# Layer-0 ring release gathered behind the Vector engine's row sums, with a small copy added in the layer-norm moments stage

A Trainium2 kernel in raw Bass, reviewed for correctness before it was run.

## The reference

~~~python
import numpy as np
import jax
import jax.numpy as jnp
def _softmax(x, axis=-1):
    return jax.nn.softmax(x, axis=axis)
def _gelu(x):
    return jax.nn.gelu(x, approximate=True)
def _silu(x):
    return jax.nn.silu(x)
def _sigmoid(x):
    return jax.nn.sigmoid(x)
def _layernorm(x, axis=-1, eps=1e-5):
    m = jnp.mean(x, axis=axis, keepdims=True)
    v = jnp.var(x, axis=axis, keepdims=True)
    return (x - m) / jnp.sqrt(v + eps)
def _scatter_add(tgt, idx, src, axis=0):
    return tgt.at[idx].add(src)
def _segment_sum(src, seg, n):
    return jax.ops.segment_sum(src, seg, n)
kernel_name = 'mk_adj_resnorm_d4_adj_128_875174'
def setup_inputs(seed: int = 0):
    np.random.seed(seed)
    _w = jnp.asarray
    def _rec_inputs():
        import jax
        import jax.numpy as jnp
        _gk = jax.random.key(seed)
        x = -0.000929 + 1 * jax.random.normal(jax.random.fold_in(_gk, 1), (8192, 128), jnp.float32)
        _a = jax.random.bernoulli(jax.random.fold_in(_gk, 2), 0.000976562, (8192, 8192))
        _a = jnp.logical_or(_a, jnp.eye(8192, dtype=bool))
        _af = _a.astype(jnp.float32)
        _af = _af * jax.random.uniform(jax.random.fold_in(_gk, 3), (8192, 8192), jnp.float32, 0.05, 1)
        adj = _af
        return x, adj
    x, adj = _rec_inputs()
    def _L0_gnn_setup():
        import jax, jax.numpy as jnp
        import numpy as np
        N = 8192
        H = 128
        key = jax.random.key(seed)
        k_x, k_A, k_W = jax.random.split(key, 3)
        x = jax.random.normal(k_x, (N, H), dtype=jnp.float32)
        A = jax.random.uniform(k_A, (N, N), dtype=jnp.float32)
        alpha = jnp.array([0.5], dtype=jnp.float32)
        bound = 1.0 / np.sqrt(H)
        W = jax.random.uniform(k_W, (H, H), dtype=jnp.float32, minval=-bound, maxval=bound)
        b = jnp.zeros((H,), dtype=jnp.float32)
        t = jnp.zeros((1,), dtype=jnp.float32)
        return {'t': t, 'x': x, 'A': A, 'alpha': alpha, 'W': W, 'b': b}
    _L0_gnn_all = _L0_gnn_setup()
    _L0_gnn_in = {k: v for k, v in _L0_gnn_all.items() if k in ('t', 'alpha', 'W', 'b', )}
    del _L0_gnn_all
    def _L1_gnn_setup():
        import jax, jax.numpy as jnp
        import numpy as np
        N, E, D = (8192, 8192, 128)
        key = jax.random.key(seed)
        k1, k2 = jax.random.split(key)
        X = jax.random.normal(k1, (N, D), dtype=jnp.float32)
        H = jax.random.uniform(k2, (N, E), dtype=jnp.float32)
        return {'X': X, 'H': H}
    _L1_gnn_all = _L1_gnn_setup()
    _L1_gnn_in = {k: v for k, v in _L1_gnn_all.items() if k in ()}
    del _L1_gnn_all
    def _L2_gnn_setup():
        import jax, jax.numpy as jnp
        import numpy as np
        N_NODES = 8192
        IN_FEATURES = 128
        OUT_FEATURES = 128
        key = jax.random.key(seed)
        k_x, k_adj, k_w, k_b = jax.random.split(key, 4)
        x = jax.random.normal(k_x, (N_NODES, IN_FEATURES), dtype=jnp.float32)
        adj = jax.random.uniform(k_adj, (N_NODES, N_NODES), dtype=jnp.float32)
        bound = 1.0 / np.sqrt(IN_FEATURES)
        W = jax.random.uniform(k_w, (OUT_FEATURES, IN_FEATURES), dtype=jnp.float32, minval=-bound, maxval=bound)
        b = jax.random.uniform(k_b, (OUT_FEATURES,), dtype=jnp.float32, minval=-bound, maxval=bound)
        return {'x': x, 'adj': adj, 'W': W, 'b': b}
    _L2_gnn_all = _L2_gnn_setup()
    _L2_gnn_in = {k: v for k, v in _L2_gnn_all.items() if k in ('W', 'b', )}
    del _L2_gnn_all
    def _L3_gnn_setup():
        import jax, jax.numpy as jnp
        import numpy as np
        N = 8192
        F_IN = 128
        F_OUT = 128
        key = jax.random.key(seed)
        k1, k2, k3, k4, k5 = jax.random.split(key, 5)
        x = jax.random.normal(k1, (N, F_IN), dtype=jnp.float32)
        adj = jax.random.uniform(k2, (N, N), dtype=jnp.float32)
        kernel = jax.random.normal(k3, (F_IN, F_OUT), dtype=jnp.float32) * 0.05
        bias = jax.random.normal(k4, (F_OUT,), dtype=jnp.float32) * 0.05
        beta = jax.random.uniform(k5, (N,), dtype=jnp.float32)
        return {'x': x, 'adj': adj, 'kernel': kernel, 'bias': bias, 'beta': beta}
    _L3_gnn_all = _L3_gnn_setup()
    _L3_gnn_in = {k: v for k, v in _L3_gnn_all.items() if k in ('kernel', 'bias', 'beta', )}
    del _L3_gnn_all
    return {
        "x": x,
        "adj": adj,
        "L0_gnn_t": _L0_gnn_in["t"],
        "L0_gnn_alpha": _L0_gnn_in["alpha"],
        "L0_gnn_W": _L0_gnn_in["W"],
        "L0_gnn_b": _L0_gnn_in["b"],
        "L2_gnn_W": _L2_gnn_in["W"],
        "L2_gnn_b": _L2_gnn_in["b"],
        "L3_gnn_kernel": _L3_gnn_in["kernel"],
        "L3_gnn_bias": _L3_gnn_in["bias"],
        "L3_gnn_beta": _L3_gnn_in["beta"],
    }
def reference(x, adj, L0_gnn_t, L0_gnn_alpha, L0_gnn_W, L0_gnn_b, L2_gnn_W, L2_gnn_b, L3_gnn_kernel, L3_gnn_bias, L3_gnn_beta):
    import jax
    import jax.numpy as jnp
    def _L0_gnn_ref(t, x, A, alpha, W, b):
        import jax, jax.numpy as jnp
        import numpy as np
        N = 8192
        H = 128
        a = alpha[0]
        A_prime = a * A
        diag = jnp.diagonal(A_prime) + (1.0 - a)
        A_prime = A_prime.at[jnp.arange(N), jnp.arange(N)].set(diag)
        out_degree = A_prime.sum(axis=1)
        inv_deg = jnp.where(out_degree == 0.0, 0.0, 1.0 / out_degree)
        x = inv_deg[:, None] * A_prime @ x
        x = x @ W.T + b
        return jax.nn.relu(x)
    def _L1_gnn_ref(X, H):
        import jax, jax.numpy as jnp
        import numpy as np
        N, E, D = (8192, 8192, 128)
        msg = jnp.matmul(H.T, X)
        inv_deg = 1.0 / H.sum(axis=0)
        inv_deg = jnp.where(jnp.isinf(inv_deg), 0.0, inv_deg)
        return msg * inv_deg[:, None]
    def _L2_gnn_ref(x, adj, W, b):
        import jax, jax.numpy as jnp
        import numpy as np
        N_NODES = 8192
        IN_FEATURES = 128
        OUT_FEATURES = 128
        rowsum = adj.sum(axis=1) + 1e-08
        d_inv_sqrt = rowsum ** (-0.5)
        adj_norm = d_inv_sqrt[:, None] * adj * d_inv_sqrt[None, :]
        out = adj_norm @ x
        out = out @ W.T + b
        return out
    def _L3_gnn_ref(x, adj, kernel, bias, beta):
        import jax, jax.numpy as jnp
        import numpy as np
        N = 8192
        F_IN = 128
        F_OUT = 128
        inv_deg = 1.0 / (jnp.sum(adj, axis=1) + beta)
        agg = adj @ x + beta[:, None] * x
        out = inv_deg[:, None] * agg @ kernel + bias
        return out
    x = _layernorm(x + _L0_gnn_ref(L0_gnn_t, x, adj, L0_gnn_alpha, L0_gnn_W, L0_gnn_b), axis=-1)
    x = _layernorm(x + _L1_gnn_ref(x, adj), axis=-1)
    x = _layernorm(x + _L2_gnn_ref(x, adj, L2_gnn_W, L2_gnn_b), axis=-1)
    x = _layernorm(x + _L3_gnn_ref(x, adj, L3_gnn_kernel, L3_gnn_bias, L3_gnn_beta), axis=-1)
    return x
_drawn_inputs = setup_inputs
def setup_inputs(seed=0):
    import zlib
    import numpy as np
    out = dict(_drawn_inputs(seed))
    spreads = {'L0_gnn_b': (0.0, 0.1)}
    factors = {}
    for name, (base, spread) in spreads.items():
        noise = np.random.default_rng([zlib.crc32(name.encode()), seed]).standard_normal(out[name].shape)
        drawn = base * np.exp(spread * noise) if base else spread * noise
        out[name] = jnp.asarray(drawn.astype(out[name].dtype))
    for name, factor in factors.items():
        out[name] = (out[name] * factor).astype(out[name].dtype)
    return out
~~~

## The kernel before

This version passed the check below.

~~~python
import concourse.bass as bass
from concourse import mybir
from contextlib import ExitStack
P = 128
EPS = 1e-5
def build(nc: bass.Bass, x_in, adj, alpha, W0, b0, W2, b2, K3, b3, beta, out, x_plain):
    F32, F32R = mybir.dt.float32, mybir.dt.float32r
    ALU, ACT, AX = mybir.AluOpType, mybir.ActivationFunctionType, mybir.AxisListType
    N, F = x_in.shape
    BLOCKS = N // P
    BLOCK_ROWS = 4
    SUPER = BLOCK_ROWS * P
    SUPERS = N // SUPER
    CHUNK = 512
    GROUPS = N // CHUNK
    PER_CHUNK = CHUNK // P
    WIDE = 1024
    WIDES = N // WIDE
    RING = 4
    BANKS = 4
    LAG = 2
    HALVES = WIDE // 512
    DIAGONAL_AT = BLOCKS - 4
    FACTORS_AT = 44
    LOADS = {0: RING, 1: RING + SUPERS * GROUPS}
    LOADS[2] = LOADS[1] + WIDES * BLOCKS // 2
    LOADS[3] = LOADS[2] + SUPERS * GROUPS
    TURN = {0: 0, 2: SUPERS * BLOCKS, 3: 2 * SUPERS * BLOCKS}
    ctx = ExitStack()
    with ctx:
        def sb(name, shape, dt=F32):
            return ctx.enter_context(nc.sbuf_tensor(name, shape, dt))
        def sem(name):
            return ctx.enter_context(nc.semaphore(name))
        x_high = [sb(f"x_high{i}", [P, BLOCKS, F], F32R) for i in range(2)]
        x_low = [sb(f"x_low{i}", [P, BLOCKS, F], F32R) for i in range(2)]
        ring = sb("ring", [P, RING, BLOCK_ROWS, CHUNK])
        parts = sb("parts", [P, BANKS, 2, 512], F32R)
        acc_sb = sb("acc_sb", [P, WIDE])
        w_nat = acc_sb[:, 0:2 * F].rearrange("p (w f) -> p w f", w=2)
        beta_rows = acc_sb[0:BLOCKS, 2 * F:2 * F + P]
        x_res = sb("x_res", [P, 2, BLOCK_ROWS, F])
        u = sb("u", [P, BLOCK_ROWS, F])
        x_new = sb("x_new", [P, BLOCK_ROWS, F])
        diag = sb("diag", [P, BLOCK_ROWS, P])
        identity = sb("identity", [P, P])
        diag0 = sb("diag0", [P, P])
        w_mov = sb("w_mov", [P, 3, F])
        bias = sb("bias", [P, 3, F])
        a_bc = sb("a_bc", [P, 1])
        one_minus_a = sb("one_minus_a", [P, 1])
        beta_col = sb("beta_col", [P, BLOCKS])
        row_parts = sb("row_parts", [P, 2, GROUPS, SUPERS])
        row_acc = sb("row_acc", [P, 2, CHUNK])
        row_sum = sb("row_sum", [P, BLOCKS])
        col_parts = sb("col_parts", [P, BLOCKS, SUPERS])
        col_sum = sb("col_sum", [P, BLOCKS])
        col_factor = sb("col_factor", [P, BLOCKS])
        degree3 = sb("degree3", [P, BLOCKS])
        d_half = sb("d_half", [P, BLOCKS])
        small = row_acc[:].rearrange("p a (k b) -> p (a k) b", b=BLOCKS)
        deg = sb("deg", [P, 5, BLOCK_ROWS])
        stats = sb("stats", [P, BLOCK_ROWS, 6])
        moments = sb("moments", [P, BLOCK_ROWS, 2])
        var = sb("var", [P, BLOCK_ROWS])
        sd = sb("sd", [P, BLOCK_ROWS])
        rs = sb("rs", [P, BLOCK_ROWS])
        rt = sb("rt", [P, 4, BLOCK_ROWS])
        psum = ctx.enter_context(nc.psum_tensor("psum", [P, 8, 512], F32))
        ACC, Y, JUNK = 4, 5, 6
        arrived = [sem(f"arrived{i}") for i in range(RING)]
        const_in = sem("const_in")
        made = sem("made")
        setup_pe = sem("setup_pe")
        setup_dve = sem("setup_dve")
        x0_high_ready = sem("x0_high_ready")
        x0_ready = sem("x0_ready")
        transposed = sem("transposed")
        high_ready = sem("high_ready")
        low_ready = sem("low_ready")
        products = sem("products")
        acc_copied = sem("acc_copied")
        y_ready = sem("y_ready")
        y_used = sem("y_used")
        res_in = [sem("res_in0"), sem("res_in1")]
        res_used = sem("res_used")
        diag_ready = sem("diag_ready")
        wide_high = sem("wide_high")
        wide_low = sem("wide_low")
        wide_products = sem("wide_products")
        wide_copied = sem("wide_copied")
        rows_act = sem("rows_act")
        rows_dve = sem("rows_dve")
        rows_pool = sem("rows_pool")
        rows_done = sem("rows_done")
        deg_steps = sem("deg_steps")
        stats_ready = sem("stats_ready")
        moments_ready = sem("moments_ready")
        var_ready = sem("var_ready")
        sd_ready = sem("sd_ready")
        root_steps = sem("root_steps")
        new_ready = sem("new_ready")
        scaled_ready = sem("scaled_ready")
        split_high = sem("split_high")
        split_done = sem("split_done")
        stored = sem("stored")
        factors = sem("factors")
        factor_root = sem("factor_root")
        DEG_STEPS, ROOT_STEPS = 6, 5
        def unit(layer, t):
            return layer * SUPERS + t
        def turned(layer, s):
            return TURN[layer] // BLOCKS + s
        def slot_count(layer, g, per, s):
            return (s * (per // RING) + (LOADS[layer] + g) // RING + 1) * 16
        def res_value(layer, pair, parity):
            before = {0: 0, 1: SUPERS * (1 - parity), 2: SUPERS * 3 // 2, 3: SUPERS * 5 // 2}[layer]
            return (before + pair + 1) * 16
        (SUMS, DEGREE, DEGREE2, SCALE, RESIDUAL, STATS, MOMENTS, VARIANCE, ROOT, ROOT2, NORM, TIMES_D,
         LOW) = range(13)
        def stage_at(start, spacing, block):
            stage, rest = divmod(block - start, spacing)
            return stage if rest == 0 and 0 <= stage <= LOW else None
        ALONE, PAIR_ROWS, PAIR_WIDE = (8, 2), ((4, 1), (20, 1)), ((4, 2), (34, 2))
        def stages(block, pending, wide):
            if pending is None:
                return
            layer, t, pair = pending
            if layer != 1:
                stage = stage_at(*ALONE, block)
                if stage is not None:
                    yield layer, t, 0, t, stage
                return
            for parity in range(2):
                stage = stage_at(*(PAIR_WIDE if wide else PAIR_ROWS)[parity], block)
                if stage is not None:
                    yield layer, t + parity, parity, pair, stage
        adj_chunks = adj.rearrange("(s r p) c -> s p r c", r=BLOCK_ROWS, p=P)
        adj_wides = adj.rearrange("(k r p) (q c) -> k q p r c", r=2, p=P, c=WIDE)
        x_in_quarters = x_in.rearrange("(q b p) f -> q p b f", q=RING, p=P)
        x_units = [x.rearrange("(t b p) f -> t p b f", b=BLOCK_ROWS, p=P) for x in (x_in, *x_plain, out)]
        block = ctx.enter_context(nc.Block())
        @block.sync
        def _(sp):
            def store(layer, t):
                sp.wait_ge(new_ready, unit(layer, t) + 1)
                sp.dma_start(x_units[layer + 1][t], x_new[:]).then_inc(stored, 16)
            def superblock(layer, s, pending):
                start = isinstance(s, int)
                for g in range(GROUPS):
                    n = LOADS[layer] + g
                    if start and g < RING and layer == 0:
                        sp.wait_ge(x0_ready, g + 1)
                    elif start and g < RING and layer == 2:
                        sp.wait_ge(wide_low, WIDES * BLOCKS - 2 * (RING - g - 1))
                    else:
                        sp.wait_ge(transposed, TURN[layer] + s * BLOCKS + (g - RING + 1) * PER_CHUNK)
                        if layer == 0:
                            sp.wait_ge(rows_act, s * GROUPS + g - RING + 1)
                            sp.wait_ge(rows_dve, s * GROUPS + g - RING + 1)
                            last = g - RING + 1 if g < RING else max(g - RING, 1)
                            sp.wait_ge(rows_pool, s * (GROUPS - 1) + last)
                    sp.dma_start(ring[:, n % RING], adj_chunks[s, :, :, g * CHUNK:(g + 1) * CHUNK])\
                        .then_inc(arrived[n % RING], 16)
                    if g == 8 and pending and pending[0] == 1:
                        store(1, SUPERS - 2)
                    if g == 13:
                        if pending:
                            layer_before, t, _ = pending
                            store(layer_before, SUPERS - 1 if layer_before == 1 else t)
                        if layer >= 2 and start:
                            sp.wait_ge(stored, 16 * unit(layer, 0))
                            if layer == 2:
                                sp.wait_ge(y_used, unit(2, 0))
                        if layer != 0 or not start:
                            sp.wait_ge(res_used, turned(layer, s))
                        sp.dma_start(x_res[:, 0], x_units[layer][s]).then_inc(res_in[0], 16)
            def wide_load(q, k):
                n = LOADS[1] + k
                if isinstance(q, int) and k < RING:
                    last = SUPERS * GROUPS - RING + k + 1
                    sp.wait_ge(transposed, last * PER_CHUNK)
                    sp.wait_ge(rows_act, last)
                    sp.wait_ge(rows_dve, last)
                    sp.wait_ge(rows_pool, last - SUPERS)
                else:
                    sp.wait_ge(wide_low, q * BLOCKS + 2 * (k - RING + 1))
                sp.dma_start(ring[:, n % RING].rearrange("p r c -> p (r c)").rearrange("p (r c) -> p r c", r=2),
                             adj_wides[k, q]).then_inc(arrived[n % RING], 16)
            def load_pair(q):
                for parity in range(2):
                    if isinstance(q, int):
                        sp.wait_ge(res_used, SUPERS)
                    else:
                        sp.wait_ge(y_used, unit(1, 2 * q - 1 + parity))
                    sp.dma_start(x_res[:, parity], x_units[1][2 * q + parity]).then_inc(res_in[parity], 16)
            for q in range(RING):
                sp.dma_start(ring[:, q].rearrange("p r c -> p (r c)").rearrange("p (b f) -> p b f", f=F),
                             x_in_quarters[q]).then_inc(arrived[q], 16)
            for to, of in ((a_bc[:], alpha.partition_broadcast(P)), (bias[:, 0], b0.partition_broadcast(P)),
                           (bias[:, 1], b2.partition_broadcast(P)), (bias[:, 2], b3.partition_broadcast(P)),
                           (w_nat[:, 0], W0), (w_nat[:, 1], W2), (w_mov[:, 2], K3),
                           (beta_rows, beta.rearrange("(b p) -> b p", p=P))):
                sp.dma_start(to, of).then_inc(const_in, 16)
            superblock(0, 0, None)
            with sp.Fori(1, SUPERS) as s:
                superblock(0, s, (0, s - 1, None))
            for k in range(BLOCKS // 2):
                wide_load(0, k)
                if k == 24:
                    store(0, SUPERS - 1)
                    sp.wait_ge(stored, 16 * SUPERS)
                    load_pair(0)
            with sp.Fori(1, WIDES) as q:
                for k in range(BLOCKS // 2):
                    wide_load(q, k)
                    if k == 20:
                        store(1, 2 * q - 2)
                store(1, 2 * q - 1)
                load_pair(q)
            superblock(2, 0, (1, SUPERS - 2, None))
            with sp.Fori(1, SUPERS) as s:
                superblock(2, s, (2, s - 1, None))
            superblock(3, 0, (2, SUPERS - 1, None))
            with sp.Fori(1, SUPERS) as s:
                superblock(3, s, (3, s - 1, None))
            store(3, SUPERS - 1)
            sp.wait_ge(stored, 16 * 4 * SUPERS)
        @block.tensor
        def _(pe):
            def turn(layer, s, c):
                g = c // PER_CHUNK
                n = LOADS[layer] + g
                if c % PER_CHUNK == 0:
                    pe.wait_ge(arrived[n % RING], slot_count(layer, g, GROUPS, s))
                if layer == 2 and c == 0 and isinstance(s, int):
                    pe.wait_ge(wide_copied, WIDES)
                if TURN[layer] + c >= BANKS or not isinstance(s, int):
                    pe.wait_ge(low_ready, TURN[layer] + s * BLOCKS + c - BANKS + 1)
                at = (c % PER_CHUNK) * P
                for r in range(BLOCK_ROWS):
                    last = nc.tensor.transpose(psum[:, c % BANKS, r * P:(r + 1) * P],
                                               ring[:, n % RING, r, at:at + P], identity[:])
                last.then_inc(transposed, 1)
            def multiply(layer, s, c):
                high, low, i = x_high[layer % 2], x_low[layer % 2], c % BANKS
                if c == 0 and not (layer == 0 and isinstance(s, int)):
                    pe.wait_ge(acc_copied, turned(layer, s))
                if isinstance(s, int) and s == 0:
                    if layer == 0 and c % (BLOCKS // RING) == 0:
                        pe.wait_ge(x0_ready, c // (BLOCKS // RING) + 1)
                    if layer != 0 and c % BLOCK_ROWS == 0:
                        pe.wait_ge(split_done, unit(layer - 1, c // BLOCK_ROWS) + 1)
                pe.wait_ge(low_ready, TURN[layer] + s * BLOCKS + c + 1)
                if c == DIAGONAL_AT and layer != 2:
                    pe.wait_ge(res_in[0], res_value(layer, s, 0))
                    if layer == 3:
                        pe.wait_ge(diag_ready, s + 1)
                    for r in range(BLOCK_ROWS):
                        nc.tensor.matmul(psum[:, ACC, r * P:(r + 1) * P], x_res[:, 0, r],
                                         diag0[:] if layer == 0 else diag[:, r], start=False, stop=False,
                                         skip_group_check=True)
                nc.tensor.matmul(psum[:, ACC], high[:, c], parts[:, i, 0], start=(c == 0), stop=False)
                nc.tensor.matmul(psum[:, ACC], high[:, c], parts[:, i, 1], start=False, stop=False)
                nc.tensor.matmul(psum[:, ACC], low[:, c], parts[:, i, 0], start=False, stop=(c == BLOCKS - 1))\
                    .then_inc(products, 1)
            def project(layer, t):
                pe.wait_ge(acc_copied, turned(layer, t) + 1)
                if layer != 0 or not isinstance(t, int) or t > 0:
                    pe.wait_ge(y_used, unit(layer, t))
                for r in range(BLOCK_ROWS):
                    last = nc.tensor.matmul(psum[:, Y, r * P:(r + 1) * P], acc_sb[:, r * P:(r + 1) * P],
                                            w_mov[:, {0: 0, 2: 1, 3: 2}[layer]], start=True, stop=True)
                last.then_inc(y_ready, 1)
            def turn_back(q):
                pe.wait_ge(wide_copied, q + 1)
                for parity in range(2):
                    pe.wait_ge(y_used, unit(1, 2 * q - 1 + parity))
                    for r in range(BLOCK_ROWS):
                        at = parity * SUPER + r * P
                        last = nc.tensor.transpose(psum[:, Y + parity, r * P:(r + 1) * P],
                                                   acc_sb[:, at:at + P], identity[:])
                    last.then_inc(y_ready, 1)
            def superblock(layer, s, first, pending):
                for c in range(BLOCKS):
                    turn(layer, s, c)
                    if c >= LAG:
                        multiply(layer, s, c - LAG)
                    elif not first:
                        multiply(layer, s - 1, BLOCKS + c - LAG)
                    if c == 5 and pending:
                        if pending[0] == 1:
                            turn_back(WIDES - 1)
                        else:
                            project(*pending)
            def row_layer(layer, pending):
                superblock(layer, 0, True, pending)
                with pe.Fori(1, SUPERS) as s:
                    superblock(layer, s, False, (layer, s - 1))
                for c in range(BLOCKS - LAG, BLOCKS):
                    multiply(layer, SUPERS - 1, c)
            def wide_block(q, b):
                i, first = 2 * (b % 2), isinstance(q, int)
                if b == 0 and first:
                    pe.wait_ge(low_ready, SUPERS * BLOCKS)
                elif b == 0:
                    pe.wait_ge(wide_copied, q)
                if b % BLOCK_ROWS == 0 and first:
                    pe.wait_ge(split_done, b // BLOCK_ROWS + 1)
                pe.wait_ge(wide_low, q * BLOCKS + b + 1)
                for h in range(HALVES):
                    nc.tensor.matmul(psum[:, h], x_high[1][:, b], parts[:, i + h, 0], start=(b == 0), stop=False)
                    nc.tensor.matmul(psum[:, h], x_high[1][:, b], parts[:, i + h, 1], start=False, stop=False)
                for h in range(HALVES):
                    last = nc.tensor.matmul(psum[:, h], x_low[1][:, b], parts[:, i + h, 0], start=False,
                                            stop=(b == BLOCKS - 1))
                last.then_inc(wide_products, 1)
            pe.wait_ge(made, 2)
            pe.wait_ge(const_in, 16 * 8)
            nc.tensor.transpose(psum[:, Y, 0:P], w_nat[:, 0], identity[:])
            nc.tensor.transpose(psum[:, Y, P:2 * P], w_nat[:, 1], identity[:])
            nc.tensor.transpose(psum[:, Y, 2 * P:2 * P + BLOCKS], beta_rows, identity[0:BLOCKS, 0:BLOCKS])\
                .then_inc(setup_pe, 1)
            pe.wait_ge(setup_dve, 5)
            row_layer(0, None)
            for b in range(BLOCKS):
                wide_block(0, b)
                if b == 2:
                    project(0, SUPERS - 1)
            with pe.Fori(1, WIDES) as q:
                for b in range(BLOCKS):
                    wide_block(q, b)
                    if b == 2:
                        turn_back(q - 1)
            row_layer(2, (1, None))
            row_layer(3, (2, SUPERS - 1))
            project(3, SUPERS - 1)
        def wide_tile(n, b):
            at = (b % 2) * WIDE
            return ring[:, n % RING].rearrange("p r c -> p (r c)")[:, at:at + WIDE]\
                .rearrange("p (h c) -> p h c", h=HALVES)
        @block.scalar
        def _(act):
            def high_part(layer, s, c):
                i, n = c % BANKS, TURN[layer] + c
                act.wait_ge(transposed, n + s * BLOCKS + 1)
                if layer == 2 and isinstance(s, int) and c < BANKS:
                    act.wait_ge(wide_products, WIDES * BLOCKS)
                elif n >= BANKS or not isinstance(s, int):
                    act.wait_ge(products, n + s * BLOCKS - BANKS + 1)
                sums = {"accum_out": col_parts[:, c, bass.ds(s, 1)]} if layer == 0 else {}
                nc.scalar.activation(parts[:, i, 0], psum[:, i], ACT.Copy, **sums).then_inc(high_ready, 1)
            def row_sums(s, g):
                n = LOADS[0] + g
                act.wait_ge(arrived[n % RING], slot_count(0, g, GROUPS, s))
                if g >= 2 or not isinstance(s, int):
                    act.wait_ge(rows_act, s * GROUPS + g - 1)
                nc.scalar.activation(psum[:, JUNK + g % 2], ring[:, n % RING, 0], ACT.Copy,
                                     accum_out=row_parts[:, 0, g, bass.ds(s, 1)]).then_inc(rows_act, 1)
            def copy_acc(layer, t):
                act.wait_ge(products, TURN[layer] + (t + 1) * BLOCKS)
                if layer != 0 or not isinstance(t, int):
                    act.wait_ge(y_ready, unit(layer, t))
                nc.scalar.activation(acc_sb[:, 0:SUPER], psum[:, ACC], ACT.Copy).then_inc(acc_copied, 1)
            def root(layer, t):
                act.wait_ge(var_ready, unit(layer, t) + 1)
                nc.scalar.activation(sd[:], var[:], ACT.Sqrt).then_inc(sd_ready, 1)
            def split(layer, t):
                if layer == 1:
                    act.wait_ge(scaled_ready, t + 1)
                else:
                    act.wait_ge(new_ready, unit(layer, t) + 1)
                nc.scalar.activation(x_high[(layer + 1) % 2][:, bass.ds(t * BLOCK_ROWS, BLOCK_ROWS), :],
                                     (u if layer == 1 else x_new)[:], ACT.Copy).then_inc(split_high, 1)
            def close(block, pending, wide):
                for layer, t, _, _, stage in stages(block - 1, pending, wide):
                    if stage == VARIANCE:
                        root(layer, t)
                    if stage == TIMES_D and layer != 3:
                        split(layer, t)
            def superblock(layer, s, pending):
                for c in range(BLOCKS):
                    high_part(layer, s, c)
                    if layer == 0 and c % PER_CHUNK == 2:
                        row_sums(s, c // PER_CHUNK)
                    if c == LAG and pending and pending[0] == layer:
                        copy_acc(layer, pending[1])
                    close(c, pending, False)
            def wide_high_part(q, b):
                k, i = b // 2, 2 * (b % 2)
                n = LOADS[1] + k
                if b % 2 == 0:
                    act.wait_ge(arrived[n % RING], slot_count(1, k, BLOCKS // 2, q))
                if b < 2 and isinstance(q, int):
                    act.wait_ge(products, SUPERS * BLOCKS)
                else:
                    act.wait_ge(wide_products, q * BLOCKS + b - 1)
                nc.scalar.activation(parts[:, i:i + 2, 0], wide_tile(n, b), ACT.Copy).then_inc(wide_high, 1)
            def copy_wide(q):
                act.wait_ge(wide_products, (q + 1) * BLOCKS)
                act.wait_ge(y_ready, unit(1, 2 * q))
                for h in range(HALVES):
                    last = nc.scalar.activation(acc_sb[:, h * 512:(h + 1) * 512], psum[:, h], ACT.Copy)
                last.then_inc(wide_copied, 1)
            act.wait_ge(const_in, 16 * 8)
            for q in range(RING):
                act.wait_ge(arrived[q], 16)
                to = x_high[0][:, q * (BLOCKS // RING):(q + 1) * (BLOCKS // RING)].rearrange("p b f -> p (b f)")
                nc.scalar.activation(to, ring[:, q].rearrange("p r c -> p (r c)"), ACT.Identity, scale=a_bc[:])\
                    .then_inc(x0_high_ready, 1)
            superblock(0, 0, None)
            with act.Fori(1, SUPERS) as s:
                superblock(0, s, (0, s - 1, None))
            copy_acc(0, SUPERS - 1)
            for b in range(BLOCKS):
                wide_high_part(0, b)
                close(b, (0, SUPERS - 1, None), True)
                if b == FACTORS_AT + 2:
                    act.wait_ge(factors, 7)
                    nc.scalar.activation(small[:, 1], small[:, 0], ACT.Sqrt).then_inc(factor_root, 1)
            with act.Fori(1, WIDES) as q:
                for b in range(BLOCKS):
                    wide_high_part(q, b)
                    if b == 0:
                        copy_wide(q - 1)
                    close(b, (1, 2 * q - 2, None), True)
            copy_wide(WIDES - 1)
            superblock(2, 0, (1, SUPERS - 2, None))
            with act.Fori(1, SUPERS) as s:
                superblock(2, s, (2, s - 1, None))
            copy_acc(2, SUPERS - 1)
            superblock(3, 0, (2, SUPERS - 1, None))
            with act.Fori(1, SUPERS) as s:
                superblock(3, s, (3, s - 1, None))
            copy_acc(3, SUPERS - 1)
            root(3, SUPERS - 1)
        @block.vector
        def _(dve):
            def low_part(layer, s, c):
                i = c % BANKS
                dve.wait_ge(high_ready, TURN[layer] + s * BLOCKS + c + 1)
                nc.vector.tensor_tensor(parts[:, i, 1], psum[:, i], parts[:, i, 0].bitcast(F32), ALU.subtract)\
                    .then_inc(low_ready, 1)
            def row_sums(s, g):
                n = LOADS[0] + g
                dve.wait_ge(arrived[n % RING], slot_count(0, g, GROUPS, s))
                nc.vector.tensor_reduce(row_parts[:, 1, g, bass.ds(s, 1)], ring[:, n % RING, 1], AX.X, ALU.add)\
                    .then_inc(rows_dve, 1)
            def rows(tensor, t):
                return tensor[:, bass.ds(t * BLOCK_ROWS, BLOCK_ROWS)]
            def unit_row_sums(t):
                dve.wait_ge(rows_act, (t + 1) * GROUPS)
                dve.wait_ge(rows_dve, (t + 1) * GROUPS)
                nc.vector.tensor_reduce(row_sum[:, bass.ds(t * BLOCK_ROWS, 2)],
                                        row_parts[:, :, :, bass.ds(t, 1)].rearrange("p r g a -> p r (g a)"),
                                        AX.X, ALU.add)
                dve.wait_ge(rows_pool, (t + 1) * (GROUPS - 1))
                nc.vector.tensor_reduce(row_sum[:, bass.ds(t * BLOCK_ROWS + 2, 2)], row_acc[:], AX.X, ALU.add)\
                    .then_inc(rows_done, 1)
            def degree(t, second):
                def after(k):
                    dve.wait_ge(deg_steps, t * DEG_STEPS + k)
                if not second:
                    dve.wait_ge(rows_done, t + 1)
                    nc.vector.tensor_scalar(deg[:, 0], rows(row_sum, t), a_bc[:], one_minus_a[:], ALU.mult, ALU.add)\
                        .then_inc(deg_steps, 1)
                    after(1)
                    nc.vector.tensor_scalar(deg[:, 1], deg[:, 0], 0.0, None, ALU.is_equal).then_inc(deg_steps, 1)
                    after(2)
                    nc.vector.tensor_tensor(deg[:, 2], deg[:, 0], deg[:, 1], ALU.add).then_inc(deg_steps, 1)
                    return
                after(3)
                nc.vector.reciprocal(deg[:, 0], deg[:, 2]).then_inc(deg_steps, 1)
                nc.vector.tensor_scalar(deg[:, 4], deg[:, 1], -1.0, 1.0, ALU.mult, ALU.add).then_inc(deg_steps, 1)
                after(5)
                nc.vector.tensor_tensor(deg[:, 3], deg[:, 0], deg[:, 4], ALU.mult).then_inc(deg_steps, 1)
            def scale(layer, t, parity, pair):
                dve.wait_ge(y_ready, unit(layer, t) + 1)
                if layer == 0:
                    dve.wait_ge(deg_steps, (t + 1) * DEG_STEPS)
                    by = deg[:, 3]
                elif layer == 2:
                    by = rows(d_half, t)
                    if isinstance(t, int) and t == 0:
                        dve.wait_ge(split_done, unit(2, 0))
                else:
                    by = rows(col_factor if layer == 1 else degree3, t)
                if layer == 1:
                    dve.wait_ge(res_in[parity], res_value(1, pair, parity))
                    dve.wait_ge(split_done, unit(1, t))
                for r in range(BLOCK_ROWS):
                    plus = x_res[:, parity, r] if layer == 1 else bias[:, {0: 0, 2: 1, 3: 2}[layer]]
                    last = nc.vector.scalar_tensor_tensor(u[:, r], psum[:, Y + parity, r * P:(r + 1) * P],
                                                          by[:, r:r + 1], plus, ALU.mult, ALU.add)
                last.then_inc(y_used, 1)
            def residual(layer, t):
                dve.wait_ge(y_used, unit(layer, t) + 1)
                dve.wait_ge(res_in[0], res_value(layer, t, 0))
                if layer == 0:
                    done = nc.vector.scalar_tensor_tensor(u[:], u[:], 0.0, x_res[:, 0], ALU.max, ALU.add)
                else:
                    done = nc.vector.tensor_tensor(u[:], u[:], x_res[:, 0], ALU.add)
                done.then_inc(res_used, 1)
            def close(block, pending, wide):
                for layer, t, parity, pair, stage in stages(block, pending, wide):
                    close_stage(layer, t, parity, pair, stage)
            def close_stage(layer, t, parity, pair, stage):
                    n = unit(layer, t)
                    if stage == SUMS and layer == 0:
                        unit_row_sums(t)
                    if stage == DEGREE and layer == 0:
                        degree(t, False)
                    if stage == DEGREE2 and layer == 0:
                        degree(t, True)
                    if stage == SCALE:
                        scale(layer, t, parity, pair)
                    if stage == RESIDUAL and layer != 1:
                        residual(layer, t)
                    if stage == STATS:
                        if layer == 1:
                            dve.wait_ge(y_used, n + 1)
                        else:
                            dve.wait_ge(res_used, turned(layer, t) + 1)
                        for r in range(BLOCK_ROWS):
                            last = nc.vector.bn_stats(stats[:, r], u[:, r])
                        last.then_inc(stats_ready, 1)
                    if stage == MOMENTS:
                        dve.wait_ge(stats_ready, n + 1)
                        for r in range(BLOCK_ROWS):
                            last = nc.vector.bn_aggr(moments[:, r], stats[:, r])
                        last.then_inc(moments_ready, 1)
                    if stage == VARIANCE:
                        dve.wait_ge(moments_ready, n + 1)
                        nc.vector.tensor_scalar(var[:], moments[:, :, 1], EPS, None, ALU.add).then_inc(var_ready, 1)
                    if stage == ROOT:
                        dve.wait_ge(sd_ready, n + 1)
                        nc.vector.reciprocal(rs[:], sd[:]).then_inc(root_steps, 1)
                        dve.wait_ge(root_steps, n * ROOT_STEPS + 1)
                        nc.vector.tensor_tensor(rt[:, 0], var[:], rs[:], ALU.mult).then_inc(root_steps, 1)
                        dve.wait_ge(root_steps, n * ROOT_STEPS + 2)
                        nc.vector.tensor_tensor(rt[:, 1], rt[:, 0], rs[:], ALU.mult).then_inc(root_steps, 1)
                    if stage == ROOT2:
                        dve.wait_ge(root_steps, n * ROOT_STEPS + 3)
                        nc.vector.tensor_scalar(rt[:, 2], rt[:, 1], -0.5, 1.5, ALU.mult, ALU.add)\
                            .then_inc(root_steps, 1)
                        dve.wait_ge(root_steps, n * ROOT_STEPS + 4)
                        nc.vector.tensor_tensor(rt[:, 3], rt[:, 2], rs[:], ALU.mult).then_inc(root_steps, 1)
                    if stage == NORM:
                        dve.wait_ge(root_steps, (n + 1) * ROOT_STEPS)
                        if not (layer == 0 and isinstance(t, int) and t == 0):
                            dve.wait_ge(stored, 16 * n)
                            dve.wait_ge(split_done, min_split(layer, t))
                        for r in range(BLOCK_ROWS):
                            last = nc.vector.tensor_scalar(x_new[:, r], u[:, r], moments[:, r, 0:1],
                                                           rt[:, 3, r:r + 1], ALU.subtract, ALU.mult)
                        last.then_inc(new_ready, 1)
                    if stage == TIMES_D and layer == 1:
                        dve.wait_ge(new_ready, n + 1)
                        by = rows(d_half, t)
                        for r in range(BLOCK_ROWS):
                            last = nc.vector.tensor_scalar(u[:, r], x_new[:, r], by[:, r:r + 1], None,
                                                           ALU.mult)
                        last.then_inc(scaled_ready, 1)
                    if stage == LOW and layer != 3:
                        dve.wait_ge(split_high, n + 1)
                        span = bass.ds(t * BLOCK_ROWS, BLOCK_ROWS)
                        nc.vector.tensor_tensor(x_low[(layer + 1) % 2][:, span, :],
                                                (u if layer == 1 else x_new)[:],
                                                x_high[(layer + 1) % 2][:, span, :].bitcast(F32), ALU.subtract)\
                            .then_inc(split_done, 1)
            def min_split(layer, t):
                return unit(3, 0) if layer == 3 else unit(layer, t)
            def diagonal(s):
                dve.wait_ge(products, TURN[3] + s * BLOCKS)
                for r in range(BLOCK_ROWS):
                    last = nc.vector.tensor_scalar(diag[:, r], identity[:],
                                                   rows(beta_col, s)[:, r:r + 1], None, ALU.mult)
                last.then_inc(diag_ready, 1)
            def superblock(layer, s, pending):
                for c in range(BLOCKS):
                    low_part(layer, s, c)
                    if layer == 0 and c % PER_CHUNK == 2:
                        row_sums(s, c // PER_CHUNK)
                    if layer == 3 and c == 40:
                        diagonal(s)
                    close(c, pending, False)
            def wide_low_part(q, b):
                i, n = 2 * (b % 2), LOADS[1] + b // 2
                dve.wait_ge(wide_high, q * BLOCKS + b + 1)
                nc.vector.tensor_tensor(parts[:, i:i + 2, 1], wide_tile(n, b), parts[:, i:i + 2, 0].bitcast(F32),
                                        ALU.subtract).then_inc(wide_low, 1)
            def layer_factors(part):
                def after(k):
                    dve.wait_ge(factors, k)
                if part == 0:
                    nc.vector.tensor_reduce(col_sum[:], col_parts[:], AX.X, ALU.add).then_inc(factors, 1)
                    after(1)
                    nc.vector.tensor_scalar(small[:, 2], col_sum[:], 0.0, None, ALU.is_equal).then_inc(factors, 1)
                    after(2)
                    nc.vector.tensor_tensor(small[:, 3], col_sum[:], small[:, 2], ALU.add).then_inc(factors, 1)
                    after(3)
                    nc.vector.reciprocal(small[:, 4], small[:, 3]).then_inc(factors, 1)
                    nc.vector.tensor_scalar(small[:, 5], small[:, 2], -1.0, 1.0, ALU.mult, ALU.add)\
                        .then_inc(factors, 1)
                    after(5)
                    nc.vector.tensor_tensor(col_factor[:], small[:, 4], small[:, 5], ALU.mult).then_inc(factors, 1)
                    nc.vector.tensor_scalar(small[:, 0], row_sum[:], 1e-8, None, ALU.add).then_inc(factors, 1)
                if part == 1:
                    nc.vector.tensor_tensor(small[:, 6], row_sum[:], beta_col[:], ALU.add).then_inc(factors, 1)
                    after(8)
                    nc.vector.reciprocal(degree3[:], small[:, 6]).then_inc(factors, 1)
                    dve.wait_ge(factor_root, 1)
                    nc.vector.reciprocal(small[:, 7], small[:, 1]).then_inc(factors, 1)
                    after(10)
                    nc.vector.tensor_tensor(small[:, 8], small[:, 0], small[:, 7], ALU.mult).then_inc(factors, 1)
                    after(11)
                    nc.vector.tensor_tensor(small[:, 9], small[:, 8], small[:, 7], ALU.mult).then_inc(factors, 1)
                    after(12)
                    nc.vector.tensor_scalar(small[:, 10], small[:, 9], -0.5, 1.5, ALU.mult, ALU.add)\
                        .then_inc(factors, 1)
                    after(13)
                    nc.vector.tensor_tensor(d_half[:], small[:, 10], small[:, 7], ALU.mult).then_inc(factors, 1)
                    after(14)
            dve.wait_ge(const_in, 16 * 8)
            nc.vector.tensor_scalar(one_minus_a[:], a_bc[:], -1.0, 1.0, ALU.mult, ALU.add).then_inc(setup_dve, 1)
            dve.wait_ge(setup_dve, 1)
            dve.wait_ge(made, 2)
            nc.vector.tensor_scalar(diag0[:], identity[:], one_minus_a[:], None, ALU.mult).then_inc(setup_dve, 1)
            dve.wait_ge(setup_pe, 1)
            for i in range(2):
                nc.vector.tensor_copy(w_mov[:, i], psum[:, Y, i * P:(i + 1) * P]).then_inc(setup_dve, 1)
            nc.vector.tensor_copy(beta_col[:], psum[:, Y, 2 * P:2 * P + BLOCKS]).then_inc(setup_dve, 1)
            dve.wait_ge(setup_dve, 5)
            for q in range(RING):
                span = slice(q * (BLOCKS // RING), (q + 1) * (BLOCKS // RING))
                dve.wait_ge(x0_high_ready, q + 1)
                nc.vector.scalar_tensor_tensor(x_low[0][:, span].rearrange("p b f -> p (b f)"),
                                               ring[:, q].rearrange("p r c -> p (r c)"), a_bc[:],
                                               x_high[0][:, span].rearrange("p b f -> p (b f)").bitcast(F32),
                                               ALU.mult, ALU.subtract).then_inc(x0_ready, 1)
            superblock(0, 0, None)
            with dve.Fori(1, SUPERS) as s:
                superblock(0, s, (0, s - 1, None))
            for b in range(BLOCKS):
                wide_low_part(0, b)
                close(b, (0, SUPERS - 1, None), True)
                if b == FACTORS_AT:
                    layer_factors(0)
                if b == FACTORS_AT + 4:
                    layer_factors(1)
            with dve.Fori(1, WIDES) as q:
                for b in range(BLOCKS):
                    wide_low_part(q, b)
                    close(b, (1, 2 * q - 2, q - 1), True)
            superblock(2, 0, (1, SUPERS - 2, WIDES - 1))
            with dve.Fori(1, SUPERS) as s:
                superblock(2, s, (2, s - 1, None))
            superblock(3, 0, (2, SUPERS - 1, None))
            with dve.Fori(1, SUPERS) as s:
                superblock(3, s, (3, s - 1, None))
            for stage in range(LOW + 1):
                close_stage(3, SUPERS - 1, 0, None, stage)
        @block.gpsimd
        def _(pool):
            nc.gpsimd.memset(identity[:], 0.0).then_inc(made, 1)
            pool.wait_ge(made, 1)
            nc.gpsimd.affine_select(out=identity[:], in_=identity[:], compare_op=ALU.not_equal, fill=1.0, base=0,
                                    pattern=[[-1, P]], channel_multiplier=1).then_inc(made, 1)
            def row_sums(s):
                for g in range(GROUPS):
                    n = LOADS[0] + g
                    pool.wait_ge(arrived[n % RING], slot_count(0, g, GROUPS, s))
                    if g == 0:
                        continue
                    if g == 1:
                        before = ring[:, LOADS[0] % RING, 2:4]
                        if not isinstance(s, int):
                            pool.wait_ge(rows_done, s)
                    else:
                        before = row_acc[:]
                        pool.wait_ge(rows_pool, s * (GROUPS - 1) + g - 1)
                    nc.gpsimd.tensor_tensor(row_acc[:], before, ring[:, n % RING, 2:4], ALU.add)\
                        .then_inc(rows_pool, 1)
            row_sums(0)
            with pool.Fori(1, SUPERS) as s:
                row_sums(s)
_ARGS = ["x", "adj", "L0_gnn_alpha", "L0_gnn_W", "L0_gnn_b", "L2_gnn_W", "L2_gnn_b", "L3_gnn_kernel",
         "L3_gnn_bias", "L3_gnn_beta"]
def kernel(x, adj, L0_gnn_t, L0_gnn_alpha, L0_gnn_W, L0_gnn_b, L2_gnn_W, L2_gnn_b, L3_gnn_kernel,
           L3_gnn_bias, L3_gnn_beta):
    import numpy as np
    import concourse.bacc as bacc
    from concourse.bass_utils import run_bass_kernel_spmd
    given = [x, adj, L0_gnn_alpha, L0_gnn_W, L0_gnn_b, L2_gnn_W, L2_gnn_b, L3_gnn_kernel, L3_gnn_bias,
             L3_gnn_beta]
    nc = bacc.Bacc("TRN2", target_bir_lowering=False, num_devices=1)
    arrays, args = {}, []
    for name, value in zip(_ARGS, given):
        a = np.ascontiguousarray(value)
        arrays[f"in_{name}"] = a
        args.append(nc.dram_tensor(f"in_{name}", a.shape, mybir.dt.from_np(a.dtype), kind="ExternalInput").ap())
    out = nc.dram_tensor("out", x.shape, mybir.dt.float32, kind="ExternalOutput").ap()
    plain = [nc.dram_tensor(f"x{i + 1}_plain", x.shape, mybir.dt.float32, kind="Internal").ap() for i in range(3)]
    build(nc, *args, out, plain)
    return run_bass_kernel_spmd(nc, [arrays], core_ids=[0]).results[0]["out"]
~~~

## The change

In layer 0 four engines read each adjacency chunk in `ring`: TensorE transposes it, and ScalarE, VectorE and GpSimd each take part of its row sums. The sync queue used to wait on four semaphores before refilling a slot. Now VectorE collects the other readers' completions before its own row sum, which moves to the last block of the chunk, so one wait on `rows_dve` frees the slot. The moments stage also copies one column of `stats` into the scratch `rt[:, 0]`.

~~~diff
--- before.py
+++ after.py
@@ -153,14 +153,13 @@
                         sp.wait_ge(x0_ready, g + 1)
                     elif start and g < RING and layer == 2:
                         sp.wait_ge(wide_low, WIDES * BLOCKS - 2 * (RING - g - 1))
                     else:
-                        sp.wait_ge(transposed, TURN[layer] + s * BLOCKS + (g - RING + 1) * PER_CHUNK)
+                        loads_before = s * GROUPS + g - RING + 1
                         if layer == 0:
-                            sp.wait_ge(rows_act, s * GROUPS + g - RING + 1)
-                            sp.wait_ge(rows_dve, s * GROUPS + g - RING + 1)
-                            last = g - RING + 1 if g < RING else max(g - RING, 1)
-                            sp.wait_ge(rows_pool, s * (GROUPS - 1) + last)
+                            sp.wait_ge(rows_dve, loads_before)
+                        else:
+                            sp.wait_ge(transposed, TURN[layer] + loads_before * PER_CHUNK)
                     sp.dma_start(ring[:, n % RING], adj_chunks[s, :, :, g * CHUNK:(g + 1) * CHUNK])\
                         .then_inc(arrived[n % RING], 16)
                     if g == 8 and pending and pending[0] == 1:
                         store(1, SUPERS - 2)
@@ -178,12 +177,9 @@
             def wide_load(q, k):
                 n = LOADS[1] + k
                 if isinstance(q, int) and k < RING:
                     last = SUPERS * GROUPS - RING + k + 1
-                    sp.wait_ge(transposed, last * PER_CHUNK)
-                    sp.wait_ge(rows_act, last)
                     sp.wait_ge(rows_dve, last)
-                    sp.wait_ge(rows_pool, last - SUPERS)
                 else:
                     sp.wait_ge(wide_low, q * BLOCKS + 2 * (k - RING + 1))
                 sp.dma_start(ring[:, n % RING].rearrange("p r c -> p (r c)").rearrange("p (r c) -> p r c", r=2),
                              adj_wides[k, q]).then_inc(arrived[n % RING], 16)
@@ -443,8 +439,10 @@
                     .then_inc(low_ready, 1)
             def row_sums(s, g):
                 n = LOADS[0] + g
                 dve.wait_ge(arrived[n % RING], slot_count(0, g, GROUPS, s))
+                dve.wait_ge(rows_act, s * GROUPS + g + 1)
+                dve.wait_ge(rows_pool, s * (GROUPS - 1) + max(g, 1))
                 nc.vector.tensor_reduce(row_parts[:, 1, g, bass.ds(s, 1)], ring[:, n % RING, 1], AX.X, ALU.add)\
                     .then_inc(rows_dve, 1)
             def rows(tensor, t):
                 return tensor[:, bass.ds(t * BLOCK_ROWS, BLOCK_ROWS)]
@@ -525,8 +523,9 @@
                             last = nc.vector.bn_stats(stats[:, r], u[:, r])
                         last.then_inc(stats_ready, 1)
                     if stage == MOMENTS:
                         dve.wait_ge(stats_ready, n + 1)
+                        nc.vector.tensor_copy(rt[:, 0], stats[:, :, 0])
                         for r in range(BLOCK_ROWS):
                             last = nc.vector.bn_aggr(moments[:, r], stats[:, r])
                         last.then_inc(moments_ready, 1)
                     if stage == VARIANCE:
@@ -578,9 +577,9 @@
                 last.then_inc(diag_ready, 1)
             def superblock(layer, s, pending):
                 for c in range(BLOCKS):
                     low_part(layer, s, c)
-                    if layer == 0 and c % PER_CHUNK == 2:
+                    if layer == 0 and c % PER_CHUNK == PER_CHUNK - 1:
                         row_sums(s, c // PER_CHUNK)
                     if layer == 3 and c == 40:
                         diagonal(s)
                     close(c, pending, False)
~~~

## The check

The check is the build for the chip, then a run in the instruction-level simulator with its race detector on. The run must end, and the outputs must be finite and agree with the reference within bounds. The ways it can end:

A. it passes
B. a data race: two accesses to the same memory (SBUF, PSUM or DRAM) that nothing orders, a PSUM bank conflict among them
C. a semaphore race: a wait that different increments can meet, or an increment or clear that is not ordered with a wait and can change what the wait sees
D. deadlock or hang: instructions wait on each other for ever, whether the build finds the cycle, the simulator stops, or the run times out
E. NaN or inf turns up in an output or on the way
F. wrong values: finite, but they differ from the reference by more than the check allows
G. a read of memory that was never written or still holds another tile's data, or an access out of bounds
H. the build refuses the kernel: no space, an operand or instruction that the hardware rules do not allow, or a check of the builder such as low-precision accumulation
I. the chip stops the program with an error

## The review, before the run

**Ring slots, what a refill must cover.** Slot `g % 4` is read by PE (transposes), ACT (`ring[:, n % RING, 0]`), DVE (row 1) and Pool (rows 2:4). The refill now waits only for `sp.wait_ge(rows_dve, loads_before)`, with `loads_before = s*16 + g - 3`. That names the load four earlier, in the same slot.
- PE: `row_sums(s, g)` follows `low_part` of c = 4g+3. That waits for `high_ready`, which ACT raises after `transposed` reaches s*64+4g+4. All four transposes are covered.
- ACT: `rows_act >= s*16+g+1` is exactly load (s, g). ACT issues it at c = 4g+2, before `high_part(4g+3)`, so this wait adds no cycle.
- Pool: it makes 15 increments per superblock and none at g = 0. Rows 2:4 of load 0 are read by the g = 1 add, so `s*15 + max(g, 1)` is the right count.

As a cover against overwriting, the new wait is complete. The wide loads use the same chain with `last` = 253 to 256 and are also covered.

**Can the new DVE waits be met?** For superblock 0 they can. Pool's g = 1 add needs only loads 0 and 1, and both are issued after `x0_ready`.

Superblock 1 is different. At c = 3 DVE runs `row_sums(1, 0)` and waits for `rows_pool >= 1*15 + 1 = 16`.
- Superblock 0 left `rows_pool` at 15. The sixteenth increment is Pool's g = 1 add of superblock 1.
- Before that add Pool executes `pool.wait_ge(rows_done, s)`, here `rows_done >= 1`, because `row_acc` still holds the previous superblock's sums.
- `rows_done` is raised in one place, `unit_row_sums(t)`, on DVE. It is stage `SUMS` of the pending unit. `ALONE = (8, 2)` puts it at block 8 of the next superblock, so `unit_row_sums(0)` runs in `close(8, ...)` of superblock 1.
- DVE is in order and stands at c = 3, five blocks before that.

DVE therefore waits for Pool, and Pool waits for a later DVE instruction. No other engine raises either semaphore.

The other engines then drain to a stop:
- `low_ready` stops at 68. PE does `turn(6)` and stalls in `multiply` of block 4, which needs 69.
- ACT reaches `high_part(7)` and waits for `transposed` 72, which stays at 71.
- SP has issued loads 0 to 3 of superblock 1. It waits for `rows_dve` 17, which stays at 16.

The Trainium skill's "Debugging Trainium Hangs" lists such an unsatisfiable set of semaphore waits as a main kernel-level cause.

The version before had no such cycle. Pool's lag held only SP, at load g = 4. DVE needed only chunks 0 to 2 to reach block 8, and the four-slot ring already held them.

**Added copy in MOMENTS.** `rt[:, 0]` and `stats[:, :, 0]` are both [128, 4] fp32.
- `stats_ready` orders the read.
- The previous unit's reads of `rt[:, 0]` precede its waits on `root_steps`.
- The copy is issued before the `bn_aggr` that raises `moments_ready`, so the VARIANCE wait puts it before ROOT rewrites `rt[:, 0]`.
- The copied value is never used, so the copy is harmless dead work. It first runs after block 8 of superblock 1, which is never reached.

**Other points checked.**
- `row_parts` column writes: same indices as before; `unit_row_sums` still waits for all three counters.
- Semaphore counts: each of the `rows_*` semaphores has one incrementing engine, and the waits are monotone thresholds.
- PSUM banks, shapes, SBUF space and numerics: unchanged apart from the copy.
- Layers 2 and 3: the `transposed` threshold is algebraically the old one.

**Least trusted place:** `dve.wait_ge(rows_pool, s * (GROUPS - 1) + max(g, 1))` at g = 0, against Pool's wait on `rows_done`.

A 2%, B 2%, C 1%, D 93%, E 0.5%, F 0.5%, G 0.5%, H 0.4%, I 0.1%

Forecast: D.

## The result

The version deadlocked.

~~~text
DeadlockException: Deadlock detected!
simulate(): machine quiescent with 20 timeline(s) still parked — deadlock:
  core 0 I-11899: parked on SemWait { wait: SyncWait { sync_type: semaphore, id: 128, ant_name: Some("rows_done"), wait_mode: sem_ge_reg, wait_value: None, wait_reg: Some("Pool_Pool___fori_11885_i_snap_11888") }, receive_overhead_ns: 35 }
  core 0 I-12007: parked on SemWait { wait: SyncWait { sync_type: semaphore, id: 126, ant_name: Some("rows_dve"), wait_mode: sem_ge_reg, wait_value: None, wait_reg: Some("SP_tmp_134") }, receive_overhead_ns: 0 }
  core 0 I-12240: parked on SemWait { wait: SyncWait { sync_type: semaphore, id: 127, ant_name: Some("rows_pool"), wait_mode: sem_ge_reg, wait_value: None, wait_reg: Some("DVE_tmp_9393") }, receive_overhead_ns: 11 }
  core 0 I-12298: parked on DeviceAcquire { device: Engine { engine: Pool, component: WAIT_STAGE }, role: OTHER, parts: DeviceParts { mask: 65535, mode: 0 } }
  core 0 I-1833: parked on DeviceAcquire { device: Engine { engine: PE, component: WAIT_STAGE }, role: OTHER, parts: DeviceParts { mask: 65535, mode: 0 } }
  core 0 I-1833: parked on SemWait { wait: SyncWait { sync_type: semaphore, id: 112, ant_name: Some("low_ready"), wait_mode: sem_ge_reg, wait_value: None, wait_reg: Some("PE_tmp_1830") }, receive_overhead_ns: 29 }
  core 0 I-1834: parked on DeviceAcquire { device: Engine { engine: PE, component: WAIT_STAGE }, role: OTHER, parts: DeviceParts { mask: 65535, mode: 0 } }
  core 0 I-1835: parked on DeviceAcquire { device: Engine { engine: PE, component: WAIT_STAGE }, role: OTHER, parts: DeviceParts { mask: 65535, mode: 0 } }
  core 0 I-1837: parked on DeviceAcquire { device: Engine { engine: PE, component: WAIT_STAGE }, role: OTHER, parts: DeviceParts { mask: 65535, mode: 0 } }
  core 0 I-1838: parked on DeviceAcquire { device: Engine { engine: PE, component: WAIT_STAGE }, role: OTHER, parts: DeviceParts { mask: 65535, mode: 0 } }
  core 0 I-1839: parked on DeviceAcquire { device: Engine { engine: PE, component: WAIT_STAGE }, role: OTHER, parts: DeviceParts { mask: 65535, mode: 0 } }
  core 0 I-1840: parked on DeviceAcquire { device: Engine { engine: PE, component: WAIT_STAGE }, role: OTHER, parts: DeviceParts { mask: 65535, mode: 0 } }
  core 0 I-1842: parked on DeviceAcquire { device: Engine { engine: PE, component: WAIT_STAGE }, role: OTHER, parts: DeviceParts { mask: 65535, mode: 0 } }
[cut]
~~~

## The repair

A later version passed the same check. Against the failing version:

~~~diff
--- before.py
+++ after.py
@@ -116,8 +116,8 @@
         def res_value(layer, pair, parity):
             before = {0: 0, 1: SUPERS * (1 - parity), 2: SUPERS * 3 // 2, 3: SUPERS * 5 // 2}[layer]
             return (before + pair + 1) * 16
-        (SUMS, DEGREE, DEGREE2, SCALE, RESIDUAL, STATS, MOMENTS, VARIANCE, ROOT, ROOT2, NORM, TIMES_D,
-         LOW) = range(13)
+        (DEGREE, DEGREE2, SCALE, RESIDUAL, STATS, MOMENTS, VARIANCE, ROOT, ROOT2, NORM, TIMES_D,
+         LOW) = range(12)
         def stage_at(start, spacing, block):
             stage, rest = divmod(block - start, spacing)
             return stage if rest == 0 and 0 <= stage <= LOW else None
@@ -504,8 +504,6 @@
                     close_stage(layer, t, parity, pair, stage)
             def close_stage(layer, t, parity, pair, stage):
                     n = unit(layer, t)
-                    if stage == SUMS and layer == 0:
-                        unit_row_sums(t)
                     if stage == DEGREE and layer == 0:
                         degree(t, False)
                     if stage == DEGREE2 and layer == 0:
@@ -577,6 +575,8 @@
                 last.then_inc(diag_ready, 1)
             def superblock(layer, s, pending):
                 for c in range(BLOCKS):
+                    if c == 0 and layer == 0 and pending:
+                        unit_row_sums(pending[1])
                     low_part(layer, s, c)
                     if layer == 0 and c % PER_CHUNK == PER_CHUNK - 1:
                         row_sums(s, c // PER_CHUNK)
@@ -642,6 +642,8 @@
                 superblock(0, s, (0, s - 1, None))
             for b in range(BLOCKS):
                 wide_low_part(0, b)
+                if b == 0:
+                    unit_row_sums(SUPERS - 1)
                 close(b, (0, SUPERS - 1, None), True)
                 if b == FACTORS_AT:
                     layer_factors(0)
~~~

## Which parts matter

Each of these was run through the same check:

- only the part of the repair at lines 507 to 508 (from `if stage == SUMS and layer == 0:`) of the failing version: deadlocked, as before
- only the part of the repair at lines 580 to 580 (from `low_part(layer, s, c)`) of the failing version: failed with a data race ("RaceCondition: Single-core race (core 0) / READ(row_acc) without proper synchronization with prior op WRITE(row_acc) which is Pool instruction #26, but this READ is only synchronized with Pool instructions through #23. / Prior Instruction I-11925 :  PL TensorTensor wait:S[rows_pool]>=R[Pool_tmp_11922] out=[dt.float32@row_acc_set:[[1024, 128], [1, 1024]]] in=[dt.float32@row_acc_set:[[1024, 128], [1, 1024]], dt.float32@ring_set+1024:[[8192, 128], [1, 1024]]] op=AluOpType.add  update:S[rows_pool]++1")
- only the part of the repair at lines 645 to 645 (from `close(b, (0, SUPERS - 1, None), True)`) of the failing version: deadlocked, as before
- the repair without its part at lines 119 to 120 (from `(SUMS, DEGREE, DEGREE2, SCALE, RESIDUAL, STATS, MOMENTS, VARIANCE, ROO`) of the failing version: passed the check
- the repair without its part at lines 580 to 580 (from `low_part(layer, s, c)`) of the failing version: deadlocked, as before
- the repair without its part at lines 645 to 645 (from `close(b, (0, SUPERS - 1, None), True)`) of the failing version: deadlocked, as before

## Why

**The lines.** The change added two waits before VectorE's row sum. The fatal one is `dve.wait_ge(rows_pool, s * (GROUPS - 1) + max(g, 1))`. It joins an existing wait on GpSimd, `pool.wait_ge(rows_done, s)`, and an existing place for `unit_row_sums`: stage `SUMS`, which `ALONE = (8, 2)` puts at block 8 of the next superblock.

**Code order.** In trip s = 1 of VectorE's layer-0 loop, `row_sums(1, 0)` runs at c = 3. `unit_row_sums(0)`, the holder of `rows_done`, runs in `close(8, ...)`, later on the same engine.

**Events.**
- Superblock 0 leaves `rows_pool` at 15, because GpSimd adds for g = 1 to 15.
- In trip 1 GpSimd waits before its g = 1 add for `rows_done >= 1`.
- VectorE at c = 3 waits for `rows_pool >= 1*15 + 1 = 16`, which is that add.

VectorE waits for GpSimd, and GpSimd waits for a VectorE instruction that comes later.

The printed parks agree: `rows_done` on a Pool loop register, `rows_pool` on a DVE register, `rows_dve` on SP (load g = 4 needs 17, the value is 16), and `low_ready` on PE (block 4 needs 69, the value is 68). The message prints no register values, so the trip comes from counting. Dropping the wait for g = 0 alone would not help by the count: `row_sums(1, 1)` at c = 7 also needs 16, still before block 8 (not run).

**The repair.** Three parts work together.
- Line 580 runs `unit_row_sums(pending[1])` at c = 0, ahead of every `row_sums` of the superblock. Its own waits name only the previous superblock's counts, and VectorE's last row sum there already waited for that `rows_pool` value. `rows_done` reaches s before VectorE first needs an add of superblock s. Without this part the kernel deadlocked.
- Lines 507 to 508 drop the call at the `SUMS` stage. With line 580 alone, each unit in the loop is summed twice. The second read of `row_acc` comes after `rows_done` has let GpSimd start overwriting it, and that run failed with a race on `row_acc`. Removing the call alone deadlocked: nothing then raises `rows_done`.
- Line 645 supplies the last unit's sums in the wide layer. Without it the kernel deadlocked. Trips 1 to 15 raise `rows_done` to 15, and `degree(15, False)` waits for 16. Line 645 alone deadlocked, since it comes after the first cycle.

Lines 119 to 120, the renumbered stages, are not needed: the repair without them passed. They start the later stages one step earlier.

This is a cure. The order of the work changes so that every wait has a producer ahead of it, and the new waits on `rows_act` and `rows_pool` stay. The `tensor_copy` into `rt[:, 0]`, the thinner sync waits and the row sum's move to `PER_CHUNK - 1` are all still in the version that passed, so none of them fails the check there.

**Not settled.** The message of the run without line 645 is not printed, so its wait is taken from the code. Which trip and which read met the race with line 580 alone is not shown. The repair without only lines 507 to 508 was not run.

## On a chip

The same kernel would hang on a chip: both engines run their instructions in order and no other engine raises `rows_pool` or `rows_done`, so neither wait can be met. This rests on the code and on the Trainium skill's "Debugging Trainium Hangs", which lists unsatisfiable semaphore waits among the causes of a hang and says an execute that outlives its time limit comes back as `NRT_TIMEOUT` or as status 1204; no chip run is shown.

## The review in hindsight

The review was right, in both letter and mechanism. The deciding step was to ask of the new waits not only whether their counts cover every reader of the slot but whether they can be met. It first passed superblock 0. It then put numbers on superblock 1: `rows_pool` at 15 against a need of 16, GpSimd held by `rows_done >= 1`, and the only producer of `rows_done` at block 8, after VectorE's stop at c = 3. The knock-on stops it counted for SP and PE match the printed parks on `rows_dve` and `low_ready`.

It also cleared the added `tensor_copy`, and the version that passed still holds that line. It proposed no repair. It did not say that the g = 1 wait at c = 7 is just as unmeetable, a point that matters for anyone who would only relax the g = 0 wait it named as least trusted.

## What to carry to other kernels

When several waits are folded into one engine's completion, that engine takes on every dependency it now collects. For each new wait, find the producer, then each wait in front of that producer, and check that none needs a later instruction of the waiting engine, directly or through another engine. Count the first trip of a loop apart from the peeled one: here superblock 0 skips the `rows_done` wait and trip 1 is the first to close the cycle. When a release is moved earlier, remove the old call and supply the last unit too: one run that kept the old call raced, and one without the last unit deadlocked.
